# A change to a kernel

A Trainium2 kernel in Tile. Each change is traced through the code before it is run; then its result is given, and at the end why.

## The inputs

The reference program's inputs, by name, type and shape:

~~~text
L0_attn_x: float32 [2, 1024, 128]
L0_attn_Wq: float32 [128, 128]
L0_attn_Wk: float32 [128, 128]
L0_attn_Wv: float32 [128, 128]
L0_attn_Wo: float32 [128, 128]
L0_attn_W_down_kv: float32 [128, 32]
L0_attn_W_up_k: float32 [32, 128]
L0_attn_W_up_v: float32 [32, 128]
L0_ffn_router_w: float32 [160, 128]
L0_ffn_expert_bias: float32 [160]
L0_ffn_w_gate: float32 [160, 64, 128]
L0_ffn_w_down: float32 [160, 128, 64]
L0_ffn_w_gate_shared: float32 [64, 128]
L0_ffn_w_down_shared: float32 [128, 64]
L1_attn_M_init: float32 [128, 128]
L1_attn_eta_w: float32 [128]
L1_attn_eta_b: float32 [1]
L1_attn_alpha_w: float32 [128]
L1_attn_alpha_b: float32 [1]
L1_attn_gate_w: float32 [128]
L1_attn_gate_b: float32 [1]
L1_attn_vg_w1: float32 [128, 128]
L1_attn_vg_w2: float32 [128, 128]
L1_ffn_gate_w: float32 [8, 128]
L1_ffn_w13_weight: float32 [8, 512, 128]
L1_ffn_w2_weight: float32 [8, 128, 256]
~~~

## The kernel

This version passes the check below. Parts that the changes do not touch are left out, as marked.

~~~python
from contextlib import ExitStack
import concourse.bass as bass
import concourse.tile as tile
from concourse import mybir
from concourse.masks import make_identity
from concourse._compat import with_exitstack
F32 = mybir.dt.float32
I32 = mybir.dt.int32
BF16 = mybir.dt.bfloat16
AF = mybir.ActivationFunctionType
ALU = mybir.AluOpType
AX = mybir.AxisListType
PSUM = bass.MemoryType.PSUM
P = 128
B, S = 2, 1024
T = B * S
NT = T // P
NB = T // 512
NH, HD, DL = 16, 8, 32
NG = NH // 4
KT = S // P
CLAMP = 10000.0
DECAY = 0.01 * 0.01
SCALE = 1.0 / (128.0**0.5 + 1e-08)
NE, INTER0 = 160, 64
ROUTED_SCALE = 2.5
SENT = 12
SOME = 88
MORE = 128
PAGES = NE + MORE
FAR = -3.0e38
ONE = 32 * P * PAGES
ROUND = 1.5 * 2.0**23
CH = 64
NCH = S // CH
NE1, INTER1 = 8, 256
EPS = 1e-05
LIMIT = 2000.0
def attention_general(tc, small, xnT, wq_sb, wk_sb, wv_sb, wdn_sb, wuk_sb, wuv_sb, wo_sb,
                      ident, x_sb, ln_stats):
    nc = tc.nc
    with tc.tile_pool(name="gaw", bufs=1) as aw, tc.tile_pool(name="ga2", bufs=2) as a2, \
            tc.tile_pool(name="gps_s", bufs=2, space=PSUM) as ps_s, \
            tc.tile_pool(name="gps_t", bufs=2, space=PSUM) as ps_t, \
            tc.tile_pool(name="gps_o", bufs=1, space=PSUM) as ps_o, \
            tc.tile_pool(name="gps_m", bufs=1, space=PSUM) as ps_m:
        NF = 2 * S - P
        dec = aw.tile([P, NF], F32, tag="dec", name="dec")
# ... lines 49 to 52 left out
        for b in range(B):
            qT = aw.tile([P, NG, S], F32, tag="qT", name=f"qT_{b}")
            kT = aw.tile([P, NG, S], F32, tag="kT", name=f"kT_{b}")
            vv = aw.tile([P, KT, NG * P], F32, tag="vv", name=f"vv_{b}")
            for blk in range(2):
                cols = slice(b * S + blk * 512, b * S + (blk + 1) * 512)
                own = slice(blk * 512, (blk + 1) * 512)
                for g in range(NG):
                    pq = ps_t.tile([P, 512], F32, tag="t", name="pq")
                    nc.tensor.matmul(pq, wq_sb[:, g, :], xnT[:, cols], start=True, stop=True)
                    nc.scalar.mul(qT[:, g, own], pq, SCALE)
                pkv = ps_m.tile([P, 512], F32, tag="m", name="pkv")
                nc.tensor.matmul(pkv, wk_sb, xnT[:, cols], start=True, stop=False)
                nc.tensor.matmul(pkv, wv_sb, xnT[:, cols], start=False, stop=True)
                kvT = a2.tile([P, 512], F32, tag="kvT", name="kvT")
                nc.vector.tensor_copy(kvT, pkv)
                pl = ps_m.tile([DL, 512], F32, tag="m", name="pl")
                nc.tensor.matmul(pl, wdn_sb, kvT, start=True, stop=True)
                latT = a2.tile([DL, 512], F32, tag="latT", name="latT")
                nc.vector.tensor_copy(latT, pl)
                for g in range(NG):
                    pk = ps_t.tile([P, 512], F32, tag="t", name="pk")
                    nc.tensor.matmul(pk, wuk_sb[:, g, :], latT, start=True, stop=True)
                    nc.vector.tensor_copy(kT[:, g, own], pk)
                for i in range(4):
                    pv = ps_t.tile([P, 512], F32, tag="t", name="pv")
                    nc.tensor.matmul(pv, latT[:, i * P : (i + 1) * P], wuv_sb, start=True, stop=True)
                    nc.scalar.copy(vv[:, 4 * blk + i, :], pv)
            def scores(qt, h, rs):
                g, j = divmod(h, 4)
                rows = slice(32 * j, 32 * j + 32)
                sc = ps_s.tile([P, S], F32, tag="s", name="sc")
# ... lines 85 to 88 left out
                e = a2.tile([P, S], F32, tag="e", name="e", bufs=3)
                nc.vector.tensor_scalar(e, sc, -CLAMP, CLAMP, ALU.max, ALU.min)
                m = small.tile([P, 1], F32, tag="m", name="m")
# ... lines 92 to 94 left out
                nm = small.tile([P, 1], F32, tag="nm", name="nm")
# ... lines 96 to 98 left out
            def turned(e):
                et = a2.tile([P, KT, P], F32, tag="et", name="et", bufs=5)
                for c in range(2):
                    pt = ps_t.tile([P, 4, P], F32, tag="t", name="pt_e")
                    for i in range(4):
                        kt = 4 * c + i
                        nc.tensor.transpose(pt[:, i, :], e[:, kt * P : (kt + 1) * P], ident)
                    nc.scalar.copy(et[:, 4 * c : 4 * c + 4, :], pt)
                return et
            def values(g, o_ps, ets):
                for kt in range(KT):
                    for j in range(4):
                        c = (4 * g + j) * 32
                        nc.tensor.matmul(o_ps[32 * j : 32 * j + 32, g, :], vv[:, kt, c : c + 32],
                                         ets[j][:, kt, :], start=(kt == 0), stop=(kt == KT - 1))
            def projected(qt, o_ps, rs):
                t = b * KT + qt
                ri = small.tile([P, NH], F32, tag="ri", name="ri")
                nc.vector.reciprocal(ri, rs)
                rb = a2.tile([P, NH, 32], F32, tag="rb", name="rb", bufs=1)
                nc.gpsimd.tensor_copy(rb, ri.unsqueeze(2).to_broadcast([P, NH, 32]))
                pr = ps_m.tile([P, NG, P], F32, tag="m", name="pr")
                for g in range(NG):
                    nc.tensor.transpose(pr[:, g, :], rb[:, 4 * g : 4 * g + 4, :], ident)
                r_sb = a2.tile([P, NG, P], F32, tag="r_sb", name="r_sb", bufs=1)
                nc.scalar.copy(r_sb, pr)
                oT = a2.tile([P, NG, P], F32, tag="oT", name="oT")
                nc.vector.tensor_mul(oT, o_ps, r_sb)
                po = ps_m.tile([P, P], F32, tag="m", name="po")
# ... lines 128 to 135 left out
            for n in range(len(todo) + 1):
                if n < len(todo):
                    qt, h = todo[n]
                    if h == 0:
                        state[qt] = (ps_o.tile([P, NG, P], F32, tag="o", name="o_ps"),
                                     small.tile([P, NH], F32, tag="rs", name="rs"), [])
# ... lines 142 to 150 left out
def attention_bounded(tc, small, xnT, wq_sb, wkc, wvc, wo_sb, ident, x_sb, ln_stats,
                      up, dn, oh8, eps_t, route0, scattered):
    nc = tc.nc
    with tc.tile_pool(name="bw", bufs=1) as bw, tc.tile_pool(name="bk", bufs=1) as bk, \
            tc.tile_pool(name="bv", bufs=2) as bv, tc.tile_pool(name="bq", bufs=3) as bq, \
            tc.tile_pool(name="be", bufs=4) as be, tc.tile_pool(name="bo", bufs=2) as bo, \
            tc.tile_pool(name="ps_a", bufs=2, space=PSUM) as ps_a, \
            tc.tile_pool(name="ps_b", bufs=4, space=PSUM) as ps_b, tc.manual_schedule():
        def btile(shape, name):
            return bw.tile(shape, F32, tag=name, name=name)
# ... lines 161 to 165 left out
        vvs = [bv.tile([P, KT, NH + 1, 16], F32, tag="vv", name=f"vv{b}") for b in range(B)]
# ... lines 167 to 172 left out
        def pair(name):
            return ps_a.tile([P, 2, 512], F32, tag="a", name=name)
        def keys(b, g):
            kl[b, g] = bk.tile([P, S], F32, tag=f"kl{g}", name=f"kl{b}{g}")
            ku[b, g] = bk.tile([P, S], F32, tag=f"ku{g}", name=f"ku{b}{g}")
# ... lines 178 to 186 left out
            else:
                for blk in range(2):
                    own = slice(blk * 512, (blk + 1) * 512)
                    raw = bq.tile([P, 512], F32, tag="raw", name="kraw", bufs=2)
# ... lines 191 to 193 left out
        def values(b):
            pv = pair("pv")
            for i in range(KT):
                t = b * KT + i
                nc.tensor.matmul(pv[:, i // 4, (i % 4) * P : (i % 4 + 1) * P],
                                 xnT[:, t * P : (t + 1) * P], wvc, start=True, stop=True)
            for h in range(2):
                nc.scalar.copy(vvs[b][:, 4 * h : 4 * h + 4, 0:NH, 0:HD],
                               pv[:, h, :].rearrange("p (a h d) -> p a h d", a=4, d=HD))
        def second():
            own = x_sb[:, KT:NT, :]
            x1 = be.tile([P, KT, P], F32, tag="e", name="x1")
            nm, r, sq = [bq.tile([P, KT], F32, tag=f"s{n}", name=f"s{n}", bufs=1)
# ... lines 207 to 222 left out
            for blk in range(2):
                pt = ps_b.tile([P, 512], F32, tag="b", name="pt")
# ... lines 225 to 231 left out
        def queries(u):
            b, qb, g = units[u]
            own = slice(qb * 512, (qb + 1) * 512)
            pq = ps_b.tile([P, 512], F32, tag="b", name="pq")
            nc.tensor.matmul(pq, wq_sb[:, g, :], xnT[:, b * S + qb * 512 : b * S + (qb + 1) * 512],
                             start=True, stop=True)
            ql[u] = bq.tile([P, 512], F32, tag="ql", name="ql")
            qu[u] = bq.tile([P, 512], F32, tag="qu", name="qu")
            mp[u] = bq.tile([P, 4, 4, 2], F32, tag="mp", name="mp")
# ... lines 241 to 243 left out
            else:
                raw = bq.tile([P, 512], F32, tag="raw", name="qraw", bufs=2)
# ... lines 246 to 248 left out
        def shift(u):
            pm = ps_b.tile([P, 512], F32, tag="b", name="pm")
            for i in range(4):
                nc.tensor.transpose(pm[:, i * P : (i + 1) * P],
                                    pad[:, i, :, :].rearrange("p a b -> p (a b)"), ident)
            ms = bq.tile([P, 512], F32, tag="raw", name="ms", bufs=2)
            nc.scalar.copy(ms, pm)
            nc.gpsimd.tensor_add(qu[u], qu[u], ms)
            nc.gpsimd.tensor_add(ql[u], ql[u], ms)
        def largest(u, i, half):
# ... lines 259 to 262 left out
            if u == 0 and half:
                sa = [ps_b.tile([P, 512], F32, tag="b", name="sf") for _ in range(2)]
# ... lines 265 to 274 left out
            def after():
                if u == 0 and half:
                    for j in range(2):
                        nc.vector.tensor_reduce(mp[u][:, qt, 2 * half + j : 2 * half + j + 1, kb],
                                                sa[j], AX.X, ALU.max)
                else:
                    nc.vector.tensor_reduce(mp[u][:, qt, 2 * half : 2 * half + 2, kb], pa,
                                            AX.X, ALU.max)
            return todo, after
        def tile_of(u, k):
            return (4 * units[u][1] + k - FIRST) % KT
        FIRST = 4
        def rows_of(half, j):
            return slice(64 * half + 32 * j, 64 * half + 32 * j + 32)
        def other(u):
# ... lines 290 to 299 left out
            eo[u] = be.tile([P, 4, 512], F32, tag="eo", name="eo", bufs=1)
            for half in range(2):
                nc.scalar.activation(eo[u][:, 2 * half : 2 * half + 2, :], ps[half], AF.Exp)
        def exps(u, k, half):
            b, qb, g = units[u]
            kt = tile_of(u, k)
            if half == 1:
                es[u, k] = be.tile([P, 4, 512], F32, tag="e", name="e")
            e = es[u, k]
            ps = [ps_b.tile([P, 512], F32, tag="b", name="sb") for _ in range(2)]
# ... lines 310 to 317 left out
            def after():
                for j in range(2):
                    nc.scalar.activation(e[:, 2 * half + j, :], ps[j], AF.Exp)
            return todo, after
        def whole(u, k):
            cols = slice((k - FIRST) * P, (k - FIRST + 1) * P)
            nc.vector.copy_predicated(es[u, k][:, :, cols],
                                      upp.bitcast(I32).unsqueeze(1).to_broadcast([P, 4, P]),
                                      eo[u][:, :, cols])
        def both(*work):
            work = [w for w in work if w]
            for n in range(0, max((len(w[0]) for w in work), default=0), 2):
                for w in work:
                    for out, lhs, rhs in w[0][n : n + 2]:
                        nc.tensor.matmul(out, lhs, rhs, start=True, stop=True)
            for w in work:
                w[1]()
        def product(u, k):
# ... lines 336 to 338 left out
            o_ps = ps_b.tile([P, 512], F32, tag="b", name="o_ps")
# ... lines 340 to 344 left out
            if k == 1:
                od[u] = bo.tile([P, 512], F32, tag="od", name="od")
                nc.scalar.copy(od[u], o_ps)
            elif k == 2:
                os[u] = bo.tile([P, 512], F32, tag="o", name="o")
# ... lines 350 to 352 left out
            else:
                part = bo.tile([P, 512], F32, tag="part", name="part", bufs=1)
# ... lines 355 to 358 left out
        def sums(u):
            ps = ps_b.tile([P, 512], F32, tag="b", name="ps_r")[:, 0:16]
            for i in range(4):
                nc.tensor.matmul(ps[:, 4 * i : 4 * i + 4], os[u][:, i * P : (i + 1) * P],
                                 ident[:, HD::32], start=True, stop=True)
            ri = bo.tile([P, 16], F32, tag="ri", name="ri")
            nc.vector.reciprocal(ri, ps)
            ris[u] = bo.tile([P, 16, 32], F32, tag="rb", name="rb", bufs=1)
            nc.gpsimd.tensor_copy(ris[u], ri.unsqueeze(2).to_broadcast([P, 16, 32]))
        def divided(u):
            b, qb, g = units[u]
            pd = ps_b.tile([P, 512], F32, tag="b", name="pd")
            for i in range(4):
                nc.tensor.transpose(pd[:, i * P : (i + 1) * P],
                                    ris[u][:, 4 * i : 4 * i + 4, :].rearrange("p a b -> p (a b)"),
                                    ident)
            oT[g] = os[u]
            if g < NG - 1:
                oT[g] = bo.tile([P, 512], F32, tag=f"oT{g}", name=f"oT{g}", bufs=1)
            nc.vector.tensor_mul(oT[g], os[u], pd)
        def projected(u, po):
            b, qb, g = units[u]
            for i in range(4):
                for k in range(NG):
                    nc.tensor.matmul(po[:, i * P : (i + 1) * P], oT[k][:, i * P : (i + 1) * P],
                                     wo_sb[:, k, :], start=(k == 0), stop=(k == NG - 1))
            t = b * KT + 4 * qb
            nc.vector.tensor_add(x_sb[:, t : t + 4, :], x_sb[:, t : t + 4, :],
                                 po.rearrange("p (a b) -> p a b", a=4))
            for i in range(4):
                ln_stats(t + i)
        LEAD, N, U = 11, 9, len(units)
        when = [1, 2, 3, 4, 5, 6, 7, 8, 9, 10, 11, 12, 13, 14, 15, 16]
        routes = [route0(i, lambda name: ps_b.tile([P, 512], F32, tag="b", name=name))
# ... lines 393 to 398 left out
        for s in range(-LEAD, end + 4):
            v, i = divmod(s + LEAD, N)
            u, k = divmod(s, N)
            second = 0 <= s < end and k > 0
            first = v < U and k > 0
            i8 = i - (i > 2)
            if i == 0 and 1 <= v <= U:
                nc.vector.tensor_reduce(pad[:, :, :, HD], mp.pop(v - 1), AX.X, ALU.max, negate=True)
            both(exps(u, k, 1) if second else None, largest(v, i8, 0) if first else None)
            if 0 <= s - 2 < end and 0 <= (s - 2) % N - FIRST < 4:
                whole(*divmod(s - 2, N))
            if 0 <= s - 3 < end and (s - 3) % N:
                product(*divmod(s - 3, N))
            if k == 0 and 0 <= s < end:
                other(u)
            if i == 2 and v + 1 < U:
                queries(v + 1)
            both(exps(u, k, 0) if second else None, largest(v, i8, 1) if first else None)
            if i == 0 and 1 <= v <= U:
                shift(v - 1)
            if k == 5 and 1 <= u < U:
                sums(u - 1)
            if k == 8 and 1 <= u < U:
                divided(u - 1)
            if v == 0 and i != 3:
                next(others, None)
            if v == 0 and i in (3, 8):
                values(i // 8)
            if i == 4 and 0 <= v < NG - 1:
                keys(0, v + 1)
            if k == 4 and 5 <= u < 5 + NG:
                keys(1, u - 5)
            if i == 4 and u - 2 >= 0 and units[u - 2][2] == NG - 1:
                projected(u - 2, pair("po")[:, 0, :])
            for blk in range(NB - 1):
# ... lines 434 to 436 left out
            blk = (s - (N * 5 + 2 + when[-1] + 1)) // (4 * N)
            if 0 <= blk < NB and s < end:
                for g in sent[: blk + 1]:
                    if next(g, sent) is not sent:
                        break
        sums(U - 1)
# ... lines 443 to 448 left out
def model(ctx, tc, x, wq, wk, wv, wo, wdown, wupk, wupv, rw, ebias, wg, wd, wgs, wds,
          m0, etaalpha, eta_b, alpha_b, gw, gate_b, vg1, vg2, gw1, w13, w2, out):
    nc = tc.nc
    const = ctx.enter_context(tc.tile_pool(name="const", bufs=1))
    def cst(shape, name):
        return const.tile(shape, F32, tag=name, name=name)
    def load(ap, shape, name):
        w = cst(shape, name)
        nc.sync.dma_start(w, ap)
        return w
# ... lines 459 to 470 left out
    small = ctx.enter_context(tc.tile_pool(name="small", bufs=4))
    def ln_stats(t):
        st = small.tile([P, 6], F32, tag="st", name=f"st_{t}")
        nc.vector.bn_stats(st, x_sb[:, t, :])
        nc.vector.bn_aggr(mv[:, t, :], st)
    def ln_block(psum, xnT, blk, xn_of):
        pt = psum.tile([P, 4, P], F32, tag="m", name="pt")
        for i in range(4):
            t = 4 * blk + i
            xn = xn_of(t)
            nc.vector.tensor_scalar(xn, x_sb[:, t, :], mv[:, t, 0:1], rstd[:, t : t + 1],
                                    ALU.subtract, ALU.mult)
            nc.tensor.transpose(pt[:, i, :], xn, ident)
        nc.scalar.copy(xnT[:, blk * 512 : (blk + 1) * 512], pt.rearrange("p a b -> p (a b)"))
    fd = ctx.enter_context(tc.tile_pool(name="fd", bufs=1, space=bass.MemoryType.DRAM))
    xs = fd.tile([P * PAGES, P], F32, tag="xs", name="xs")
    ys = fd.tile([P * PAGES, P], F32, tag="ys", name="ys")
    wt = fd.tile([P * NE, P], F32, tag="wt", name="wt")
    l0w = ExitStack()
    rt = l0w.enter_context(tc.tile_pool(name="rt", bufs=1))
    def rtile(shape, name, dtype=F32):
        return rt.tile(shape, dtype, tag=name, name=name)
    U32 = mybir.dt.uint32
    tri = rtile([P, P], "tri", BF16)
    nc.gpsimd.memset(tri, float(PAGES))
    nc.gpsimd.affine_select(tri, tri, [[1, P]], ALU.is_ge, 0.0, base=-1, channel_multiplier=-1)
    nc.vector.scalar_tensor_tensor(tri, ident, float(ONE), tri, ALU.mult, ALU.add)
    consts = []
    for n, value in enumerate((1.0, float(PAGES), PAGES / P, 1.0 / P)):
        consts.append(rtile([P, P], f"const{n}", BF16))
        nc.gpsimd.memset(consts[n], value)
    ones_h, ahead, of_rows, of_cur = consts
    mid = rtile([P, 1], "mid")
    nc.gpsimd.memset(mid, float(P))
    one_e = rtile([P, NE], "one_e")
    nc.gpsimd.memset(one_e, 1.0)
    page = rtile([P, 1], "page")
    nc.gpsimd.iota(page, pattern=[[0, 1]], base=NE, channel_multiplier=1,
                   allow_small_or_imprecise_dtypes=True)
    floor_t = rtile([P, 1], "floor_t")
    nc.gpsimd.memset(floor_t, 1.0 / PAGES - 0.5 - 0.5 / (P * PAGES))
    rows = rtile([P, NE], "rows")
    nc.gpsimd.memset(rows, 0.0)
    cur = rtile([P, NE], "cur")
    nc.gpsimd.iota(cur, pattern=[[1, NE]], base=1, channel_multiplier=0,
                   allow_small_or_imprecise_dtypes=True)
    state = rtile([P, 2, NE], "state", BF16)
    nc.gpsimd.memset(state[:, 0, :], 0.0)
    nc.gpsimd.tensor_scalar(state[:, 1, :], cur, -float(P), None, ALU.add)
    given = rtile([P, 1], "given")
    nc.gpsimd.memset(given, float(NE))
    minus = rtile([P, 1], "minus")
    nc.gpsimd.memset(minus, -1.0)
    idx = rtile([P, NT, 8], "idxu", U32)
    ec = rtile([P, NB], "ec")
    xn_ = [rtile([P, 4, P], f"xn0{i}") for i in range(NB - 1)]
    pr_ = [rtile([P, 4, NE], f"pr{i}") for i in range(NB - 1)]
    key_ = [rtile([P, 4, NE], f"key{i}") for i in range(NB - 1)]
    m8_ = [rtile([P, 4, 8], f"m8{i}") for i in range(NB - 1)]
    m8s_ = [rtile([P, 4, 8], f"m8s{i}") for i in range(NB - 1)]
    x0T = rtile([P, 512], "x0T")
    mask = rtile([P, 4, NE], "mask")
    chosen = rtile([P, 4, NE], "chosen", BF16)
    crossed = rtile([P, 4, NE], "crossed")
    small_e = [rtile([P, NE], f"small_e{n}") for n in range(4)]
    small_t = [rtile([P, 4], f"small_t{n}") for n in range(4)]
    between = rtile([1, 1], "between")
    scatters = []
    def route0(i, psum):
        xn, pr, key, m8, m8s = xn_[i], pr_[i], key_[i], m8_[i], m8s_[i]
        t0 = 4 * i
        var, mean = mv[:, t0 : t0 + 4, 1], mv[:, t0 : t0 + 4, 0]
        q, y, a, nm = small_t
        nc.vector.tensor_scalar(q, var, EPS, None, ALU.add)
        nc.vector.tensor_scalar(y.bitcast(I32), q.bitcast(I32), -0.5, float(0x5F3759DF),
                                ALU.mult, ALU.add)
        nc.vector.tensor_scalar(q, q, -0.5, None, ALU.mult)
        for _ in range(3):
            nc.vector.tensor_mul(a, y, y)
            nc.vector.tensor_mul(a, a, q)
            nc.vector.scalar_tensor_tensor(y, a, 1.5, y, ALU.add, ALU.mult)
        nc.vector.scalar_tensor_tensor(nm, mean, -1.0, y, ALU.mult, ALU.mult)
        yield
        for j in range(4):
            nc.scalar.activation(xn[:, j, :], x_sb[:, t0 + j, :], AF.Identity,
                                 scale=y[:, j : j + 1], bias=nm[:, j : j + 1])
            if j == 1:
                yield
        yield
        pt = psum("pt_r")
        for j in range(4):
            nc.tensor.transpose(pt[:, j * P : (j + 1) * P], xn[:, j, :], ident)
        nc.scalar.copy(x0T, pt)
        yield
        for h in range(2):
            pl = psum("pl_f")[:, 0 : 2 * NE].rearrange("p (a e) -> p a e", a=2)
            for j in range(2):
                k = 2 * h + j
                nc.tensor.matmul(pl[:, j, :], x0T[:, k * P : (k + 1) * P], rw_sb,
                                 start=True, stop=True)
            nc.vector.tensor_add(pr[:, 2 * h : 2 * h + 2, :], pl,
                                 bias_sb.unsqueeze(1).to_broadcast([P, 2, NE]))
            yield
        (nc.gpsimd if i < NB - 1 else nc.vector).tensor_scalar(pr, pr, -80.0, None, ALU.max)
        yield
        nc.scalar.activation(pr, pr, AF.Exp, scale=-1.0)
        nc.scalar.activation(pr, pr, AF.Identity, scale=-1.0, bias=minus)
        yield
        for j in range(4):
            nc.vector.max(m8[:, j, :], pr[:, j, :])
            nc.vector.match_replace(mask[:, j, :], m8[:, j, :], pr[:, j, :], 0.0)
            if j == 1:
                yield
        nc.vector.tensor_scalar(chosen, mask, -0.5, None, ALU.is_ge)
        yield
        pn = psum("pn_r")[:, 0:NE]
        for j in range(4):
# ... lines 588 to 590 left out
        for h in range(2):
# ... lines 592 to 599 left out
            nc.scalar.activation(key[:, own, :], pv, AF.Identity, bias=mid)
            nc.scalar.activation(crossed[:, own, :], pv, AF.Identity, scale=1.0 / (P * PAGES),
                                 bias=floor_t)
            yield
# ... lines 604 to 609 left out
        nc.vector.scalar_tensor_tensor(far, e1, (P * PAGES - 1.0) * 32, more_e,
                                       ALU.add, ALU.subtract)
        nc.vector.tensor_scalar(crossed, crossed, ROUND, -ROUND, ALU.add, ALU.add)
        yield
        step = mask
        nc.vector.scalar_tensor_tensor(step, crossed, 1.0 - P * PAGES,
                                       far.unsqueeze(1).to_broadcast([P, 4, NE]),
                                       ALU.mult, ALU.add)
        nc.vector.scalar_tensor_tensor(step, crossed, 33.0, step, ALU.is_ge, ALU.mult)
        yield
        (nc.gpsimd if i < NB - 1 else nc.vector).tensor_add(key, key, step)
# ... lines 621 to 654 left out
    def scattered(i, first, end):
        for n in range(first, end):
            j, k = divmod(n, 8)
            nc.gpsimd.memset(between, 0.0)
            s = nc.gpsimd.indirect_dma_start(
                xs, bass.IndirectOffsetOnAxis(ap=idx[:, 4 * i + j, k : k + 1], axis=0),
                xn_[i][:, j, :], None).ins
            tc.declare_no_dep(s, group="rows", reason="no row is given out twice")
            tc.add_to_no_dep_group("rows", s)
            scatters.append(s)
            yield
    with tc.tile_pool(name="aw", bufs=1) as aw:
        def aload(ap, shape, name):
            w = aw.tile(shape, F32, tag=name, name=name)
            nc.sync.dma_start(w, ap)
            return w
# ... lines 671 to 697 left out
        ysr = ys.rearrange("(r n) d -> r n d", n=PAGES)
        for i in range(NE + SOME, PAGES, 8):
            nc.sync.dma_start(ysr[:, i : i + 8, :], zeros.unsqueeze(1).to_broadcast([P, 8, P]))
        wtr = wt.rearrange("(e p) c -> p e c", p=P)
# ... lines 702 to 709 left out
        xnT = aw.tile([P, T], F32, tag="xnT", name="xnT")
        wkc = aw.tile([P, NG, P], F32, tag="wkc", name="wkc")
        wvc = aw.tile([P, P], F32, tag="wvc", name="wvc")
        up = aw.tile([P, S], F32, tag="up", name="up")
        dn = aw.tile([P, S], F32, tag="dn", name="dn")
        oh8 = aw.tile([P, 1], F32, tag="oh8", name="oh8")
        with tc.tile_pool(name="a0", bufs=2) as a0, \
                tc.tile_pool(name="ps_0", bufs=2, space=PSUM) as ps_0, tc.manual_schedule():
            def once(shape, name, dtype=F32):
                return a0.tile(shape, dtype, tag=name, name=name, bufs=1)
# ... lines 720 to 732 left out
            pw = ps_0.tile([P, P], F32, tag="m", name="pw")
# ... lines 734 to 737 left out
            pw1 = ps_0.tile([DL, P], F32, tag="m", name="pw1")
# ... lines 739 to 741 left out
            def xn_of(t):
                return a0.tile([P, P], F32, tag="xn", name=f"xn_{t}", bufs=4)
            pwk = ps_0.tile([P, NG * P], F32, tag="w", name="pwk")
            nc.tensor.matmul(pwk, w1T, wuk_sb.rearrange("p a b -> p (a b)"), start=True, stop=True)
            pwv = ps_0.tile([P, P], F32, tag="w", name="pwv")
# ... lines 747 to 782 left out
            pn = ps_0.tile([P, 2 * NH], F32, tag="m", name="pn_w")
# ... lines 784 to 793 left out
            fl = aw.tile([1, 1], I32, tag="fl", name="fl")
# ... lines 795 to 802 left out
        with cond.Else():
            with tc.tile_pool(name="a1", bufs=2) as a1, \
                    tc.tile_pool(name="ps_1", bufs=2, space=PSUM) as ps_1:
# ... lines 806 to 809 left out
                for blk in (2, 3):
                    ln_block(ps_1, xnT, blk,
                             lambda t: a1.tile([P, P], F32, tag="xn", name=f"xn_{t}"))
            attention_general(tc, small, xnT, wq_sb, wk_sb, wv_sb, wdn_sb, wuk_sb, wuv_sb, wo_sb,
                              ident, x_sb, ln_stats)
            with tc.tile_pool(name="ps_r", bufs=4, space=PSUM) as ps_r:
                for i in range(NB - 1):
                    for _ in route0(i, lambda name: ps_r.tile([P, 512], F32, tag="r", name=name)):
# ... lines 818 to 820 left out
    with tc.tile_pool(name="fw", bufs=1) as fw, tc.tile_pool(name="fs", bufs=3) as fs, \
            tc.tile_pool(name="ps_g", bufs=4, space=PSUM) as ps_g, \
            tc.tile_pool(name="ps_o", bufs=1, space=PSUM) as ps_o, \
            tc.tile_pool(name="ps_s", bufs=3, space=PSUM) as ps_s:
        def ftile(shape, name):
            return fw.tile(shape, F32, tag=name, name=name)
        def side(shape, name):
            return ps_s.tile(shape, F32, tag="s", name=name)
        cD1 = fd.tile([KT, NE1 * B * P], F32, tag="cD1", name="cD1")
        l0b = ExitStack()
        l0p = l0b.enter_context(tc.tile_pool(name="l0p", bufs=1))
        wg_sb = l0p.tile([P, NE * INTER0], F32, tag="wg_sb", name="wg_sb")
        nq = NE * INTER0 // 4
        wdr = wd.rearrange("(n p) d -> p n d", p=P)
        wd_sb = l0p.tile([P, NE // 2, P], F32, tag="wd_sb", name="wd_sb")
        last_of = []
        for a, shape in ((xn_, [P, 4, P]), (pr_, [P, 4, NE]), (key_, [P, 4, NE]), (m8_, [P, 4, 8]),
                         (m8s_, [P, 4, 8])):
            a.append(ftile(shape, f"last{len(last_of)}"))
            last_of.append(a)
        sh_ = ExitStack()
        sh = sh_.enter_context(tc.tile_pool(name="sh", bufs=1))
        def shared(i):
            t0 = 4 * i
            pt = side([P, 4, P], "pt")
            for j in range(4):
                nc.tensor.transpose(pt[:, j, :], xn_[i][:, j, :], ident)
            xT = sh.tile([P, 512], F32, tag="xsh", name="xsh", bufs=3)
            nc.scalar.copy(xT, pt.rearrange("p a b -> p (a b)"))
            yield
            g_ps = ps_g.tile([INTER0, 512], F32, tag="g", name="gs_ps")
            nc.tensor.matmul(g_ps, wgs_sb, xT, start=True, stop=True)
            hh = sh.tile([INTER0, 512], F32, tag="hsh", name="hsh", bufs=1)
            nc.scalar.activation(hh, g_ps, AF.Silu)
            po = side([P, 4, P], "po_s")
            for j in range(4):
                nc.tensor.matmul(po[:, j, :], hh[:, j * P : (j + 1) * P], wds_sb,
                                 start=True, stop=True)
            nc.vector.tensor_add(x_sb[:, t0 : t0 + 4, :], x_sb[:, t0 : t0 + 4, :], po)
            yield
        widx = fw.tile([P, MORE], U32, tag="widx", name="widx")
        count = fw.tile([1, 1], I32, tag="count", name="count")
        erow = fw.tile([1, MORE], I32, tag="erow", name="erow")
        def further():
            e1 = fs.tile([P, 1], F32, tag="e1", name="e1")
            left = fs.tile([P, NB], F32, tag="left", name="left")
            nc.vector.scalar_tensor_tensor(left, ec, NE - 0.5, ec, ALU.is_lt, ALU.mult,
                                           accum_out=e1)
            eb = fs.tile([P, P], F32, tag="eb", name="eb", bufs=1)
            nc.vector.tensor_copy(eb, e1.to_broadcast([P, P]))
            pe = side([P, P], "pe_r")
            nc.tensor.matmul(pe, eb, ident, start=True, stop=True)
            nc.vector.tensor_scalar(erow, pe[0:1, :], float(P), None, ALU.mult)
            nc.vector.tensor_scalar(widx, pe, float(P), prow, ALU.mult, ALU.add)
            nc.vector.tensor_scalar(count, given[0:1, :], -float(NE), None, ALU.add)
        xsr = xs.rearrange("(r n) d -> r n d", n=PAGES)
        GP = 8
        xg, hg, wx_g = {}, {}, {}
        def fetched(n):
            xp = p3.tile([P, GP, P], F32, tag="xp", name="xp")
            ld = nc.sync.dma_start(xp, xsr[:, n * GP : (n + 1) * GP, :]).ins
            for s in scatters:
                tc.add_manual_dep(ld, s.name, mybir.DependencyInfo(mybir.DependencyClass.Sync,
                                                                   mybir.DependencyReason.DATA),
                                  reason="rows of the page")
            xg[n] = xp
            if n * GP >= NE and n not in wx_g:
                wx = p3.tile([P, GP, P], F32, tag="wx", name="wx", bufs=2)
                for q in range(GP):
                    c = n * GP + q - NE
                    nc.gpsimd.indirect_dma_start(
                        wx[:, q, :], None, wt,
                        bass.IndirectOffsetOnAxis(ap=widx[:, c : c + 1], axis=0))
                wx_g[n] = wx
        def by_sp(groups):
            for i, n in enumerate(groups):
                while i > 1 and groups[i - 2] in wx_g:
                    yield
                wx_g[n] = l0p.tile([P, GP, P], F32, tag="wx_s", name="wx_s", bufs=2)
                for q in range(GP):
                    c = n * GP + q - NE
                    at = nc.sync.value_load(erow[0:1, c : c + 1], min_val=0, max_val=(NE - 1) * P)
                    nc.sync.dma_start(wx_g[n][:, q, :], wt[bass.ds(at, P), :])
                    yield
        def turned(n):
            xp = xg[n]
            xT = p2.tile([P, GP, P], F32, tag="xT", name="xT")
            for h in range(2):
                pt = side([P, 4, P], "pt_x")
                for q in range(4):
                    nc.tensor.transpose(pt[:, q, :], xp[:, 4 * h + q, :], ident)
                if h:
                    nc.vector.tensor_copy(xT[:, 4:8, :], pt)
                else:
                    nc.scalar.copy(xT[:, 0:4, :], pt)
            xg[n] = xT
        def opened(n):
            xT = xg.pop(n)
            if n in wx_g:
                hg[n] = p2.tile([P, GP, P], F32, tag="hx", name="hx")
                g_ps = ps_g.tile([P, GP // 2, P], F32, tag="g", name="gx_ps")
                for q in range(GP):
                    half = slice(64 * (q % 2), 64 * (q % 2) + 64)
                    nc.tensor.matmul(g_ps[half, q // 2, :], wx_g[n][:, q, 0:INTER0], xT[:, q, :],
                                     start=True, stop=True)
                both = hg[n].rearrange("p (a b) d -> p a b d", b=2)
                for s in range(2):
                    for to in range(2):
                        nc.scalar.activation(both[64 * to : 64 * to + 64, :, s, :],
                                             g_ps[64 * s : 64 * s + 64], AF.Silu)
                return
            g_ps = ps_g.tile([P, GP // 2, P], F32, tag="g", name="g_ps")
            for m in range(GP // 2):
                for s in range(2):
                    e = n * GP + 2 * m + s
                    nc.tensor.matmul(g_ps[64 * s : 64 * s + 64, m, :],
                                     wg_sb[:, e * INTER0 : (e + 1) * INTER0],
                                     xT[:, 2 * m + s, :], start=True, stop=True)
            hg[n] = p2.tile([P, GP // 2, P], F32, tag="hg", name="hg")
            nc.scalar.activation(hg[n], g_ps, AF.Silu)
        def closed(n):
            h = hg.pop(n)
            y = p2.tile([P, GP, P], F32, tag="y", name="y", bufs=3)
            y_ps = [ps_g.tile([P, 512], F32, tag="g", name="y_ps") for _ in range(2)]
            wx = wx_g.pop(n, None)
            parts_ = {}
            for s in range(2):
                half = slice(64 * s, 64 * s + 64)
                if wx is None:
                    yv = y_ps[s].rearrange("p (a b) -> p a b", b=P)
                    todo = [(yv[:, m, :], h[half, m, :], wd_sb[half, n * GP // 2 + m, :])
                            for m in range(GP // 2)]
                    to = y.rearrange("p (a b) d -> p a b d", b=2)[:, :, s, :]
                else:
                    yv = y_ps[s].rearrange("p (a b) -> p a b", b=INTER0)
                    todo = [(yv[:, q, :], h[half, q, :], wx[half, q, INTER0:P]) for q in range(GP)]
                    to = y[:, :, 64 * s : 64 * s + 64]
                parts_[s] = yv, todo, to
            for pair in zip(parts_[0][1], parts_[1][1]):
                for o, lhs, rhs in pair:
                    nc.tensor.matmul(o, lhs, rhs, start=True, stop=True)
            nc.scalar.copy(parts_[0][2], parts_[0][0])
            nc.vector.tensor_copy(parts_[1][2], parts_[1][0])
            nc.sync.dma_start(ysr[:, n * GP : (n + 1) * GP, :], y)
        def pages(groups, beside, loads):
            for n in range(-2, len(groups) + 2):
                for ahead, step in ((2, fetched), (0, turned), (-1, opened), (-2, closed)):
                    if 0 <= n + ahead < len(groups):
                        step(groups[n + ahead])
                for _ in range(4):
                    next(beside, None)
                for _ in range(2):
                    next(loads, None)
        hmb = ftile([P, 2, P], "hmb")
        nc.scalar.copy(hmb, hm.unsqueeze(2).to_broadcast([P, 2, P]))
        idle = ftile([1, 1], "idle")
        outr = out.rearrange("(n p) d -> p n d", p=P)
        def of_pair(a, p):
            return a.rearrange("p (b k) c -> p b k c", b=B)[:, :, p, :]
        def roots(p):
            rt = fs.tile([P, 2, B], F32, tag="rt", name="rt")
            nc.scalar.activation(rt[:, 0, :], of_pair(mv, p)[:, :, 1], AF.Sqrt, bias=eps_t)
            nc.scalar.activation(rt[:, 1, :], of_pair(mv, p)[:, :, 1], AF.Sqrt, scale=float(P))
            return rt
        def normal(p, rt, name):
            r = fs.tile([P, B], F32, tag="rp", name="rp")
            nc.vector.reciprocal(r, rt[:, 0, :])
            nm = fs.tile([P, B], F32, tag="nmr", name="nmr")
            nc.vector.scalar_tensor_tensor(nm, of_pair(mv, p)[:, :, 0], -1.0, r, ALU.mult, ALU.mult)
            xn = f2.tile([P, B, P], F32, tag=name, name=name)
            for b in range(B):
                nc.scalar.activation(xn[:, b, :], x_sb[:, b * KT + p, :], AF.Identity,
                                     scale=r[:, b : b + 1], bias=nm[:, b : b + 1])
            return xn, r
        def turned_pair(xn, name):
            pt = side([P, B, P], "pt")
            for b in range(B):
                nc.tensor.transpose(pt[:, b, :], xn[:, b, :], ident)
            xT = f2.tile([P, B, P], F32, tag=name, name=name, bufs=3)
            nc.scalar.copy(xT, pt)
            return xT
        ready, made, x1T, x2T, xcs = {}, {}, {}, {}, {}
        def prepared(p):
            rt = roots(p)
            yield
            xn, r = normal(p, rt, "xn1")
            yield
            xnT = x1T[p] = turned_pair(xn, "x1T")
            kn = fs.tile([P, B], F32, tag="kn", name="kn")
            nc.vector.tensor_mul(kn, rt[:, 1, :], r)
            nc.vector.tensor_scalar(kn, kn, EPS, None, ALU.max)
            kw = kws[p % 2]
            nc.vector.reciprocal(kn, kn)
            nc.vector.tensor_mul(kw[:, :, 0:2], h1.unsqueeze(1).to_broadcast([P, B, 2]),
                                 kn.unsqueeze(2).to_broadcast([P, B, 2]))
            yield
            pz = side([P, B, 2], "pz")
            for b in range(B):
                nc.tensor.matmul(pz[:, b, :], xnT[:, b, :], ea_sb, start=True, stop=True)
            sg = fs.tile([P, B, 2], F32, tag="sg", name="sg")
            for n in range(2):
                nc.scalar.activation(sg[:, :, n], pz[:, :, n], AF.Tanh, scale=0.5,
                                     bias=half_b[:, n : n + 1])
            pk = side([P, B, 4], "pk_m")
            for b in range(B):
                nc.tensor.matmul(pk[:, b, :], xn[:, b, :], kw[:, b, :], start=True, stop=True)
            km = fs.tile([P, B, 2], F32, tag="km", name="km")
            nc.vector.tensor_copy(km, pk[:, :, 0:2])
            dm = fs.tile([P, B, 2], F32, tag="dm", name="dm")
# ... lines 1030 to 1034 left out
            gate = fs.tile([P, B, 2], F32, tag="gate", name="gate")
# ... lines 1036 to 1041 left out
            am = fs.tile([P, B, 2], F32, tag="am", name="am")
            bk = fs.tile([P, B, 2], F32, tag="bk", name="bk")
# ... lines 1044 to 1050 left out
        def memory(p):
            xnT = x1T.pop(p)
            outT = f2.tile([P, B, P], F32, tag="outT", name="outT")
            siT = f2.tile([P, B, P], F32, tag="siT", name="siT")
            made[p] = outT, siT
            for c in range(2):
                last = p == KT - 1 and c == 1
                own = slice(c * CH, (c + 1) * CH)
                pa = side([P, B, CH], "pa")
# ... lines 1060 to 1065 left out
                hs = fs.tile([P, B], F32, tag="hs", name="hs")
# ... lines 1067 to 1074 left out
                for b in range(B):
                    kept.append(f2.tile([P, P], F32, tag=f"kp{b}", name="kp"))
# ... lines 1077 to 1083 left out
                ss = fs.tile([P, B], F32, tag="ss", name="ss")
                news = []
                for b in range(B):
                    new = f2.tile([P, P], F32, tag=f"new{b}", name="new")
                    nc.vector.scalar_tensor_tensor(new, pe[:, b, :], bk[:, b, c : c + 1], kept[b],
                                                   ALU.mult, ALU.add)
                    sq = f2.tile([P, P], F32, tag="sq", name="sq_n")
# ... lines 1091 to 1095 left out
                nr = fs.tile([P, B], F32, tag="nr", name="nr")
# ... lines 1097 to 1103 left out
        def finished(p):
# ... lines 1105 to 1124 left out
            l8 = fs.tile([P, B, NE1], F32, tag="l8", name="l8")
            chosen = fs.tile([P, B, NE1], F32, tag="chosen", name="chosen")
            both = fs.tile([P, B], F32, tag="both", name="both")
# ... lines 1128 to 1130 left out
            pr = fs.tile([P, B, NE1], F32, tag="pr1", name="pr_g")
# ... lines 1132 to 1144 left out
            cT = f2.tile([NE1, B * P], F32, tag="cT2", name="cT2")
            nc.scalar.mul(cT, pc.rearrange("p a b -> p (a b)"), 0.5)
            nc.sync.dma_start(cD1[p].rearrange("(e t) -> e t", e=NE1), cT)
            cs = f2.tile([P, NE1, B * P], F32, tag="cb1", name="cb1")
# ... lines 1149 to 1151 left out
        def experts1(p):
            cs, xT = xcs.pop(p), x2T.pop(p).rearrange("p a b -> p (a b)")
            o_ps = ps_o.tile([P, 512], F32, tag="o", name="og_ps")[:, : B * P]
            xc, hw = {}, {}
            def weighted(e):
                xc[e] = f3.tile([P, B * P], F32, tag="xc", name="xc")
                nc.vector.tensor_mul(xc[e], xT, cs[:, e, :])
            def product(ps, e, part, rhs):
                for h in range(2):
                    at = (4 * e + 2 * part + h) * P
                    nc.tensor.matmul(ps[:, h, :], w13_sb[:, at : at + P], rhs, start=True, stop=True)
            def closed(e):
                for h in range(2):
                    nc.tensor.matmul(o_ps, w2_sb[:, 2 * e + h, :], hw[e][:, h, :],
                                     start=(e == h == 0), stop=(e == NE1 - 1 and h == 1))
            weighted(0)
            weighted(1)
            for e in range(NE1):
                g_ps = ps_g.tile([P, 2, B * P], F32, tag="g", name="gg_ps")
                product(g_ps, e, 0, xT)
                hh = f3.tile([P, 2, B * P], F32, tag="hh", name="hh_g")
                nc.scalar.activation(hh, g_ps, AF.Silu)
                yield
                u_ps = ps_g.tile([P, 2, B * P], F32, tag="g", name="u_ps")
# ... lines 1176 to 1178 left out
                hw[e] = f3.tile([P, 2, B * P], F32, tag="hw", name="hw_g")
# ... lines 1180 to 1184 left out
            o_sb = f2.tile([P, B, P], F32, tag="o_sb", name="o_sb")
# ... lines 1186 to 1188 left out
            for b in range(B):
                nc.tensor.transpose(pt[:, b, :], o_sb[:, b, :], ident)
            xb = of_pair(x_sb, p)
            nc.vector.tensor_add(xb, xb, pt)
            for b in range(B):
                nc.sync.dma_start(outr[:, b * KT + p, :], x_sb[:, b * KT + p, :])
            yield
        def gathered():
            late = []
            def add(t, k, gt):
                nc.vector.scalar_tensor_tensor(x_sb[:, t, :], gt, w8[:, t, k : k + 1],
                                               x_sb[:, t, :], ALU.mult, ALU.add)
                if k == 7:
                    ln_stats(t)
            for p in range(KT):
                for t in (p, KT + p):
                    for k in range(8):
                        gt = f3.tile([P, P], F32, tag="gt", name="gt", bufs=24)
                        nc.gpsimd.indirect_dma_start(
                            gt, None, ys, bass.IndirectOffsetOnAxis(ap=idx[:, t, k : k + 1], axis=0))
                        late.append((t, k, gt))
                        if len(late) > 16:
                            add(*late.pop(0))
                            yield
            for a in late:
                add(*a)
                yield
        def steps(g, n=1):
            for _ in range(n):
                next(g, None)
        w = weights()
        with tc.manual_schedule():
            last = route0(NB - 1, lambda name: ps_g.tile([P, 512], F32, tag="g", name=name))
            behind = scattered(NB - 2, SENT, 32)
            beside = [shared(i) for i in range(NB)]
            steps(last)
            nc.vector.memset(wg_sb[0:1, 0:1], 0.0)
            for i in range(4):
                nc.sync.dma_start(wg_sb[:, i * nq : (i + 1) * nq], wg[:, i * nq : (i + 1) * nq])
                nc.sync.dma_start(wd_sb[:, 20 * i : 20 * i + 20, :], wdr[:, 20 * i : 20 * i + 20, :])
            steps(behind, 32)
            steps(beside[0])
            steps(last, 3)
            steps(last, 2)
            steps(last, 2)
            steps(beside[1])
            steps(last, 2)
            for _ in last:
                pass
            for _ in scattered(NB - 1, 0, 32):
                pass
            further()
            loads = by_sp(range(NE // GP, (NE + SOME) // GP - 1, 2))
            for i in range(NB):
                for _ in beside[i]:
                    pass
        sh_.close()
        some = (NE + SOME) // GP
        more = nc.values_load(count[0:1, 0:1], min_val=0, max_val=MORE,
                              skip_runtime_bounds_check_because="full pages of 8 T rows")
        with tc.tile_pool(name="p2", bufs=2) as p2, tc.tile_pool(name="p3", bufs=3) as p3:
            with tc.manual_schedule():
                first, own = list(range(NE // GP, some)), list(range(NE // GP))
                mixed, own = own[:2], own[2:]
                for n in range(len(first)):
                    mixed += first[n : n + 1] + own[: 1 + n % 2]
                    own = own[1 + n % 2 :]
                pages(mixed + own, w, loads)
                for _ in w:
                    pass
            with tc.If(more > SOME):
                pages(list(range(some, PAGES // GP)), iter(()), iter(()))
        l0b.close()
        layer1 = ExitStack()
        f1 = layer1.enter_context(tc.tile_pool(name="f1", bufs=1))
        f2 = layer1.enter_context(tc.tile_pool(name="f2", bufs=2))
        f3 = layer1.enter_context(tc.tile_pool(name="f3", bufs=3))
        w13_sb = f1.tile([P, NE1 * 2 * INTER1], F32, tag="w13_sb", name="w13_sb")
        w2_sb = f1.tile([P, NE1 * 2, P], F32, tag="w2_sb", name="w2_sb")
        with tc.manual_schedule():
            sums = gathered()
            steps(sums)
            steps(sums, 15)
            for w, a in ((w13_sb[0:1, 0:1], (w13_sb, w13)),
                         (w2_sb[0:1, 0, 0:1], (w2_sb, w2.rearrange("(n p) d -> p n d", p=P)))):
                nc.gpsimd.memset(w, 0.0)
                nc.sync.dma_start(*a)
            nxt, main = prepared(0), memory(0)
            steps(nxt, 3)
            steps(main)
            steps(sums, 2)
            steps(main)
            steps(nxt)
            steps(sums, 2)
            steps(nxt)
            for _ in range(2):
                steps(main)
                steps(sums, 2)
            nxt, after, opened = prepared(1), [finished(0)], []
            steps(main)
            steps(sums, 2)
            steps(main)
            steps(after[0], 2)
            steps(sums, 2)
            steps(main)
# ... lines 1294 to 1303 left out
            for s in range(1, KT + 2):
                main = memory(s) if s < KT else iter(())
                nxt = prepared(s + 1) if s + 1 < KT else iter(())
                for j in range(NE1):
                    if j == (3 if s == 1 else 5) and s - 1 < KT:
                        opened.append(experts1(s - 1))
                    if j == 3:
# ... lines 1311 to 1324 left out
                    if j % 4 != 3:
                        steps(main)
                        if j == 6 and s < KT:
                            after = [finished(s)]
                        for f in after:
                            steps(f)
                    if j > 3:
                        steps(nxt)
                    steps(sums, 4 if s == 1 and j < 3 else 2)
                    if opened:
                        steps(opened[-1])
                    if len(opened) > 1 and j == 6:
                        opened.pop(0)
            while opened:
                for _ in opened.pop(0):
                    pass
# ... lines 1341 to 1343 left out
    def heads(w):
        n = w.shape[0]
        padded = np.zeros((n, NH, 32), w.dtype)
        padded[:, :, :HD] = w.reshape(n, NH, HD)
        return padded.reshape(n, NG, P)
# ... lines 1349 to 1376 left out
def kernel(**inputs):
# ... lines 1378 to 1382 left out
    for name, a in _laid_out(np, {k: np.asarray(v) for k, v in inputs.items()}).items():
        a = np.ascontiguousarray(a)
        arrays[f"in_{name}"] = a
        args.append(nc.dram_tensor(f"in_{name}", a.shape, mybir.dt.from_np(a.dtype),
                                   kind="ExternalInput").ap())
    args.append(nc.dram_tensor("out_x", (T, P), F32, kind="ExternalOutput").ap())
# ... lines 1389 to 1393 left out
~~~

## The check

Each version is built for the chip and then run in the instruction-level simulator with its race detector on. The run must end, and the outputs must be finite and agree with the reference within bounds. A version can fail by a data race, a semaphore race, a deadlock, NaN or inf, wrong values, a read of memory that it has not written, or a refusal by the build. The simulator fills memory that was never written with NaN and refuses most reads of bytes that still belong to an earlier tile. Tile gives a tile its slot at its first write; tiles of one tag take their slots in the order in which the code first writes them, while other ready work may be reordered; a deadlock over slots is found when the kernel is built.

## Change 1, to the kernel above

~~~diff
--- before.py
+++ after.py
@@ -528,10 +528,10 @@
     key_ = [rtile([P, 4, NE], f"key{i}") for i in range(NB - 1)]
     m8_ = [rtile([P, 4, 8], f"m8{i}") for i in range(NB - 1)]
     m8s_ = [rtile([P, 4, 8], f"m8s{i}") for i in range(NB - 1)]
-    x0T = rtile([P, 512], "x0T")
     mask = rtile([P, 4, NE], "mask")
     chosen = rtile([P, 4, NE], "chosen", BF16)
     crossed = rtile([P, 4, NE], "crossed")
+    x0T = crossed.rearrange("p a b -> p (a b)")[:, 0:512]
     small_e = [rtile([P, NE], f"small_e{n}") for n in range(4)]
     small_t = [rtile([P, 4], f"small_t{n}") for n in range(4)]
     between = rtile([1, 1], "between")
@@ -884,7 +884,7 @@
                                                                    mybir.DependencyReason.DATA),
                                   reason="rows of the page")
             xg[n] = xp
-            if n * GP >= NE and n not in wx_g:
+            if n * GP >= NE + SOME:
                 wx = p3.tile([P, GP, P], F32, tag="wx", name="wx", bufs=2)
                 for q in range(GP):
                     c = n * GP + q - NE
@@ -894,9 +894,9 @@
                 wx_g[n] = wx
         def by_sp(groups):
             for i, n in enumerate(groups):
-                while i > 1 and groups[i - 2] in wx_g:
+                while i > 2 and groups[i - 3] in wx_g:
                     yield
-                wx_g[n] = l0p.tile([P, GP, P], F32, tag="wx_s", name="wx_s", bufs=2)
+                wx_g[n] = l0p.tile([P, GP, P], F32, tag="wx_s", name="wx_s", bufs=3)
                 for q in range(GP):
                     c = n * GP + q - NE
                     at = nc.sync.value_load(erow[0:1, c : c + 1], min_val=0, max_val=(NE - 1) * P)
@@ -969,7 +969,7 @@
                         step(groups[n + ahead])
                 for _ in range(4):
                     next(beside, None)
-                for _ in range(2):
+                for _ in range(3):
                     next(loads, None)
         hmb = ftile([P, 2, P], "hmb")
         nc.scalar.copy(hmb, hm.unsqueeze(2).to_broadcast([P, 2, P]))
@@ -1238,7 +1238,7 @@
             for _ in scattered(NB - 1, 0, 32):
                 pass
             further()
-            loads = by_sp(range(NE // GP, (NE + SOME) // GP - 1, 2))
+            loads = by_sp(range(NE // GP, (NE + SOME) // GP))
             for i in range(NB):
                 for _ in beside[i]:
                     pass
~~~

### Trace

1. The hunks in order.
   - Route buffers: `x0T` stops being its own tile and becomes columns 0 to 511 of `crossed` ([P, 4, 160] F32, 640 columns).
   - `fetched`: the GpSimd gather now runs only for `n * GP >= NE + SOME`, that is 248, so n >= 31.
   - `by_sp`: the wait moves from `groups[i - 2]` to `groups[i - 3]`, and tag `wx_s` goes from 2 to 3 slots.
   - `pages`: three `next(loads)` per trip instead of two.
   - `loads`: groups 20, 22, 24, 26, 28 become 20 to 30, eleven groups.

2. Alias inside one route. `nc.scalar.copy(x0T, pt)` writes 512 columns, and four matmuls read them as `x0T[:, k * P : (k + 1) * P]`. Only later do the activations write `crossed[:, own, :]`. Does any matmul still need `x0T` then? The two `pl` passes precede `pr`, Exp, the max and the `pv` stages that lead to `crossed`. The view belongs to the same tile, so Tile orders the ScalarE write behind the PE reads. The operands stay F32 in SBUF. Columns 512 to 639 are written by the activations before `nc.vector.tensor_scalar(crossed, crossed, ...)` reads them.

3. Alias between routes. Can route i+1 write `x0T` while route i still has `crossed` to read? The bounded path spaces blocks by `4 * N` = 36 steps and `when` ends at 16. The driving lines are partly left out, but the printed spacing leaves 20 steps. The general path runs each generator to its end. The last route starts in the later `manual_schedule` block, and a remaining read of an earlier route would have had to be traced after that path's drain. The printed lines show no interleaving.

4. Who now supplies `wx_g` for groups 20 to 30? Only `by_sp`. If a group were missing at `opened`, `wg_sb` would be indexed at e = 160 or more, past its 10240 columns. If it were half loaded, matmuls would read unwritten rows. The timing must therefore be counted.

5. `mixed + own` is 0, 1, 20, 2, 21, 3, 4, 22, 5, 23, 6, 7, 24, 8, 25, 9, 10, 26, 11, 27, 12, 13, 28, 14, 29, 15, 16, 30, 17, 18, 19. Groups 20 to 30 stand at positions 2, 4, 7, 9, 12, 14, 17, 19, 22, 24, 27. Position p is opened in trip p+1 and closed in trip p+2. Before `opened`, trips -2 to p have given 3(p+3) nexts. Each group takes 8.

6. First trips: group 20 needs 8 and has 15; 21 needs 16 and has 21; 22 needs 24 and has 30. Next 25 falls in trip 6, and group 20 was popped in trip 4, so group 23 does not block. It ends at next 32, trip 8, and is opened in trip 10.

7. Middle: group 24 starts at next 33 (trip 8; 21 popped in trip 6), ends in trip 11, opened in 13. Group 25 starts in trip 11 (22 popped in 9), ends in 13, opened in 15. Group 26 runs trips 14 to 16 (23 popped in 11), opened in 18. Group 27 runs 16 to 19 (24 popped in 14), opened in 20.

8. Last: group 28 runs 19 to 21 (25 popped in 16), opened in 23. Group 29 runs 22 to 24 (26 popped in 19), opened in 25. Group 30 runs 24 to 27 (27 popped in 21), opened in 28. No next is wasted, and each load is complete in program order. The tightest are groups 27, 29 and 30, each finished one trip before use.

9. Slots and deadlock. The fourth `wx_s` tile is first written in trip 6, after `closed(20)` in trip 4 traced the last reads. SP thus waits only on PE work whose own SP loads were issued earlier. The y stores and `xp` fetches keep that direction too, so no cycle forms.

10. Indices. Group 30 gives c = 80 to 87, within `erow` [1, 128]. `erow` holds `pe[0:1, :] * P` and `widx` holds the same value plus `prow`, so `wt[bass.ds(at, P), :]` names the same 128 rows. The bound (NE - 1) * P plus P ends at the last row.

11. The `tc.If(more > SOME)` part runs groups 31 to 35. Each has n * GP >= 248, so `fetched` gathers `wx` with c = 88 to 127 before `opened`.

12. Space. `rt` loses 2048 bytes and `l0p` gains 4096, a net 2048 while p2 and p3 are open. `l0p` alone is 40960 + 40960 + 12288 bytes, and p2 plus p3 take 53248. The region is well filled, but `const` and other tiles are left out, so the total cannot be formed. The attention phase only gains room.

13. Forecast: no fault follows from the printed lines. The riskiest new access is the read of `wx_g[29][:, q, 0:INTER0]` in trip 25, closed by `for _ in range(3): next(loads, None)`, which places its eighth load in trip 24. What remains is the unseen SBUF total. The version is expected to pass.

Verdict before the run: it passes the check (chance of passing: 80 in 100).

### Result

The version passed the check. It also gave the right result on a Trainium2 chip.

## Why change 1 passed

A near version deadlocked:

~~~text
DeadlockException: Deadlock detected!
Tile wx_18283 (needed by I-18286, InstDMACopy from kernel.py::891) is waiting for a slot of tag 'wx' (without tag= or offset=, a tile's tag is its name) of pool 'p3' (bufs=1); all of that tag's slots are held by wx_18256.
Tile xT_18478 (needed by I-18490, InstTensorCopy from kernel.py::913) is waiting for a slot of tag 'xT' (without tag= or offset=, a tile's tag is its name) of pool 'p2' (bufs=2); all of that tag's slots are held by xT_18375, xT_18429.
Tile pt_x_18534 (needed by I-18535, InstMatmult from kernel.py::911) is waiting for a slot of tag 's' of pool 'ps_s' (bufs=3); all of that tag's slots are held by pt_x_18479, pt_x_18485, pt_x_18528.
[cut]
~~~

From that version to this one:

~~~diff
--- before.py
+++ after.py
@@ -529,8 +529,8 @@
     m8_ = [rtile([P, 4, 8], f"m8{i}") for i in range(NB - 1)]
     m8s_ = [rtile([P, 4, 8], f"m8s{i}") for i in range(NB - 1)]
-    x0T = rtile([P, 512], "x0T")
     mask = rtile([P, 4, NE], "mask")
     chosen = rtile([P, 4, NE], "chosen", BF16)
     crossed = rtile([P, 4, NE], "crossed")
+    x0T = crossed.rearrange("p a b -> p (a b)")[:, 0:512]
     small_e = [rtile([P, NE], f"small_e{n}") for n in range(4)]
     small_t = [rtile([P, 4], f"small_t{n}") for n in range(4)]
@@ -886,5 +886,5 @@
             xg[n] = xp
             if n * GP >= NE + SOME:
-                wx = p3.tile([P, GP, P], F32, tag="wx", name="wx", bufs=1)
+                wx = p3.tile([P, GP, P], F32, tag="wx", name="wx", bufs=2)
                 for q in range(GP):
                     c = n * GP + q - NE
~~~

The easiest place to break is the tail, `pages(list(range(some, PAGES // GP)), iter(()), iter(()))`, groups 31 to 35. All its weights come from the `wx` gathers in `fetched`. `bufs=2` on that tile keeps it right.

Each trip runs `(2, fetched), (0, turned), (-1, opened), (-2, closed)`. Trip 2 therefore writes `opened(32)` before `closed(31)`. Both draw on tag `g`: `gx_ps` of group 32 comes before the two `y_ps` of group 31. The deciding rule, given with the check, is that tiles of one tag are first written in code order.

With one slot, `wx` of group 32 waits for `closed(31)`, the last reader of group 31's `wx`. `closed(31)` needs its `y_ps`, which must follow `gx_ps` of group 32, and that matmul reads the missing `wx`. The cycle closes. The message shows `wx_18283` waiting on `wx_18256` with `bufs=1`; these are likely groups 32 and 31. The waits for `xT` and `pt_x` are likely its backlog. The message is cut, so the `g` link comes from the code.

With two slots, group 33's `wx` waits for `closed(31)` in trip 2, while `opened(33)` comes in trip 3, so the order holds. The `wx_s` ring is safe as well: group 23's first load falls in trip 6, after `closed(20)` in trip 4.

The trace in hindsight. The forecast was right. Steps 5 to 9 decided it for groups 20 to 30; the recount agrees, with groups 27, 29 and 30 each complete one trip before `opened`. Step 11 is the gap: it checks that groups 31 to 35 are gathered and that c runs 88 to 127, but never counts the `wx` slots against `opened` before `closed`, which is where the near version broke. Steps 2 and 3 leaned on left-out route lines and step 12 on an unformed SBUF total. The build settles the space. The simulator pass settles the alias of `x0T` in `crossed` on the path it ran, and the chip run gave the right result; which path either took is not printed.

To carry over. When a change alters which loader feeds which page groups, count each loader's slots against the step order: if `opened` of the next group precedes `closed` of this one and both use one PSUM tag, the weight tile held until `closed` needs two slots.
